# Sample-pair layout for the interaction operands: pair buffers, tail transposes and the dense-feature load

A Trainium2 kernel in raw Bass, reviewed for correctness before it was run.

## The reference

~~~python
import numpy as np
import jax
import jax.numpy as jnp
def _softmax(x, axis=-1):
    return jax.nn.softmax(x, axis=axis)
def _gelu(x):
    return jax.nn.gelu(x, approximate=True)
def _silu(x):
    return jax.nn.silu(x)
def _sigmoid(x):
    return jax.nn.sigmoid(x)
def _layernorm(x, axis=-1, eps=1e-05):
    m = jnp.mean(x, axis=axis, keepdims=True)
    v = jnp.var(x, axis=axis, keepdims=True)
    return (x - m) / jnp.sqrt(v + eps)
def _scatter_add(tgt, idx, src, axis=0):
    return tgt.at[idx].add(src)
def _segment_sum(src, seg, n):
    return jax.ops.segment_sum(src, seg, n)
kernel_name = 'mk_rec_standalone_d1_rec_r8_9939aa'
def setup_inputs(seed: int=0):
    np.random.seed(seed)
    _w = jnp.asarray
    def _rec_inputs():
        import jax
        import jax.numpy as jnp
        _rk = jax.random.key(seed)
        r_x_dense = -0.00338568 + 1.0005 * jax.random.normal(jax.random.fold_in(_rk, 1), (1024, 13), jnp.float32)
        r_x_sparse = jnp.stack([jax.random.randint(jax.random.fold_in(jax.random.fold_in(_rk, 2), 0), (1024,), 6, 49999, jnp.int32), jax.random.randint(jax.random.fold_in(jax.random.fold_in(_rk, 2), 1), (1024,), 4, 49989, jnp.int32), jax.random.randint(jax.random.fold_in(jax.random.fold_in(_rk, 2), 2), (1024,), 0, 49999, jnp.int32), jax.random.randint(jax.random.fold_in(jax.random.fold_in(_rk, 2), 3), (1024,), 0, 49991, jnp.int32), jax.random.randint(jax.random.fold_in(jax.random.fold_in(_rk, 2), 4), (1024,), 1, 49996, jnp.int32), jax.random.randint(jax.random.fold_in(jax.random.fold_in(_rk, 2), 5), (1024,), 1, 6250, jnp.int32), jax.random.randint(jax.random.fold_in(jax.random.fold_in(_rk, 2), 6), (1024,), 0, 49994, jnp.int32), jax.random.randint(jax.random.fold_in(jax.random.fold_in(_rk, 2), 7), (1024,), 6, 49999, jnp.int32), jax.random.randint(jax.random.fold_in(jax.random.fold_in(_rk, 2), 8), (1024,), 0, 6250, jnp.int32), jax.random.randint(jax.random.fold_in(jax.random.fold_in(_rk, 2), 9), (1024,), 5, 49999, jnp.int32), jax.random.randint(jax.random.fold_in(jax.random.fold_in(_rk, 2), 10), (1024,), 2, 49994, jnp.int32), jax.random.randint(jax.random.fold_in(jax.random.fold_in(_rk, 2), 11), (1024,), 5, 49997, jnp.int32), jax.random.randint(jax.random.fold_in(jax.random.fold_in(_rk, 2), 12), (1024,), 0, 49999, jnp.int32), jax.random.randint(jax.random.fold_in(jax.random.fold_in(_rk, 2), 13), (1024,), 1, 49998, jnp.int32), jax.random.randint(jax.random.fold_in(jax.random.fold_in(_rk, 2), 14), (1024,), 1, 49994, jnp.int32), jax.random.randint(jax.random.fold_in(jax.random.fold_in(_rk, 2), 15), (1024,), 2, 6250, jnp.int32), jax.random.randint(jax.random.fold_in(jax.random.fold_in(_rk, 2), 16), (1024,), 4, 49999, jnp.int32), jax.random.randint(jax.random.fold_in(jax.random.fold_in(_rk, 2), 17), (1024,), 0, 6250, jnp.int32), jax.random.randint(jax.random.fold_in(jax.random.fold_in(_rk, 2), 18), (1024,), 1, 49998, jnp.int32), jax.random.randint(jax.random.fold_in(jax.random.fold_in(_rk, 2), 19), (1024,), 1, 49998, jnp.int32), jax.random.randint(jax.random.fold_in(jax.random.fold_in(_rk, 2), 20), (1024,), 2, 49998, jnp.int32), jax.random.randint(jax.random.fold_in(jax.random.fold_in(_rk, 2), 21), (1024,), 2, 49995, jnp.int32), jax.random.randint(jax.random.fold_in(jax.random.fold_in(_rk, 2), 22), (1024,), 3, 49998, jnp.int32), jax.random.randint(jax.random.fold_in(jax.random.fold_in(_rk, 2), 23), (1024,), 2, 49997, jnp.int32), jax.random.randint(jax.random.fold_in(jax.random.fold_in(_rk, 2), 24), (1024,), 9, 6250, jnp.int32), jax.random.randint(jax.random.fold_in(jax.random.fold_in(_rk, 2), 25), (1024,), 2, 49993, jnp.int32)], axis=1)
        return (r_x_dense, r_x_sparse)
    r_x_dense, r_x_sparse = _rec_inputs()
    def _L0_rec_setup():
        import jax, jax.numpy as jnp
        import numpy as np
        N_DENSE = 13
        N_FIELDS = 26
        VOCAB = 6250
        K = 64
        BATCH = 2048
        HID = N_FIELDS * (N_FIELDS - 1) // 2 + N_FIELDS * K + N_DENSE
        key = jax.random.key(seed)
        ks = jax.random.split(key, 7)
        x_dense = jax.random.normal(ks[0], (BATCH, N_DENSE), dtype=jnp.float32)
        x_sparse = jax.random.randint(ks[1], (BATCH, N_FIELDS), 0, VOCAB)
        lim_e = np.sqrt(6.0 / (VOCAB + K))
        emb_tables = jax.random.uniform(ks[2], (N_FIELDS, VOCAB, K), minval=-lim_e, maxval=lim_e, dtype=jnp.float32)
        lim1 = np.sqrt(1.0 / HID)
        w1 = jax.random.uniform(ks[3], (HID, HID), minval=-lim1, maxval=lim1, dtype=jnp.float32)
        b1 = jax.random.uniform(ks[4], (HID,), minval=-lim1, maxval=lim1, dtype=jnp.float32)
        w2 = jax.random.uniform(ks[5], (HID, 1), minval=-lim1, maxval=lim1, dtype=jnp.float32)
        b2 = jax.random.uniform(ks[6], (1,), minval=-lim1, maxval=lim1, dtype=jnp.float32)
        return {'x_dense': x_dense, 'x_sparse': x_sparse, 'emb_tables': emb_tables, 'w1': w1, 'b1': b1, 'w2': w2, 'b2': b2}
    _L0_rec_all = _L0_rec_setup()
    _L0_rec_in = {k: v for k, v in _L0_rec_all.items() if k in ('emb_tables', 'w1', 'b1', 'w2', 'b2')}
    del _L0_rec_all
    return {'r_x_dense': r_x_dense, 'r_x_sparse': r_x_sparse, 'L0_rec_emb_tables': _L0_rec_in['emb_tables'], 'L0_rec_w1': _L0_rec_in['w1'], 'L0_rec_b1': _L0_rec_in['b1'], 'L0_rec_w2': _L0_rec_in['w2'], 'L0_rec_b2': _L0_rec_in['b2']}
def reference(r_x_dense, r_x_sparse, L0_rec_emb_tables, L0_rec_w1, L0_rec_b1, L0_rec_w2, L0_rec_b2):
    import jax
    import jax.numpy as jnp
    def _L0_rec_ref(x_dense, x_sparse, emb_tables, w1, b1, w2, b2):
        import jax, jax.numpy as jnp
        import numpy as np
        N_DENSE = 13
        N_FIELDS = 26
        VOCAB = 6250
        K = 64
        BATCH = 2048
        HID = N_FIELDS * (N_FIELDS - 1) // 2 + N_FIELDS * K + N_DENSE
        B = x_dense.shape[0]
        field_idx = jnp.arange(N_FIELDS)
        sparse_embed = emb_tables[field_idx[None, :], x_sparse]
        z = sparse_embed.reshape(B, N_FIELDS * K)
        gram = jnp.einsum('bik,bjk->bij', sparse_embed, sparse_embed)
        iu, ju = jnp.triu_indices(N_FIELDS, k=1)
        inner = gram[:, iu, ju]
        dnn_in = jnp.concatenate([x_dense, z, inner], axis=-1)
        h = jax.nn.relu(dnn_in @ w1 + b1)
        out = jax.nn.sigmoid(h @ w2 + b2)
        return out
    y = _L0_rec_ref(r_x_dense, r_x_sparse, L0_rec_emb_tables, L0_rec_w1, L0_rec_b1, L0_rec_w2, L0_rec_b2)
    return y
_drawn_inputs = setup_inputs
def setup_inputs(seed=0):
    import zlib
    import numpy as np
    out = dict(_drawn_inputs(seed))
    spreads = {}
    factors = {'r_x_dense': 5.385,
     'L0_rec_emb_tables': 8.0,
     'L0_rec_w1': 6.286,
     'L0_rec_b1': 8.0,
     'L0_rec_w2': 7.992}
    for name, (base, spread) in spreads.items():
        noise = np.random.default_rng([zlib.crc32(name.encode()), seed]).standard_normal(out[name].shape)
        drawn = base * np.exp(spread * noise) if base else spread * noise
        out[name] = jnp.asarray(drawn.astype(out[name].dtype))
    for name, factor in factors.items():
        out[name] = (out[name] * factor).astype(out[name].dtype)
    return out
~~~

## The kernel before

This version passed the check below.

~~~python
import concourse.bass as bass
from concourse import mybir
from contextlib import ExitStack
def product_interaction_mlp_kernel(nc, x_dense, x_sparse, emb, w1, b1, w2, b2, out):
    fp32 = mybir.dt.float32
    f32r = mybir.dt.float32r
    i32 = mybir.dt.int32
    ALU = mybir.AluOpType
    ACT = mybir.ActivationFunctionType
    AX = mybir.AxisListType
    P = 128
    BATCH, DENSE = x_dense.shape
    FIELDS, VOCAB, K = emb.shape
    HID = w1.shape[0]
    TILES = BATCH // P
    GROUP = 2
    PAIRS = FIELDS * (FIELDS - 1) // 2
    FP = FIELDS // 2
    TAIL = PAIRS + DENSE + 1
    TT = -(-TAIL // P)
    KT = FP + TT
    LAST = TAIL - (TT - 1) * P
    HALVES = 2
    CW = [502, 500]
    HW = sum(CW)
    HSTEP = HID - HW
    CHUNKS = 4
    COL = [h * HSTEP + o for h in range(HALVES) for o in (0, CW[0])]
    WIDTH = CW * HALVES
    WIDE = 3
    EARLY_PAIRS = 2
    JOINT = [[(0, 1), (1, 1), (2, 2), (4, 2), (6, 2), (8, 2), (10, 2), (12, 1)], [(0, 2), (2, 2), (4, 2), (6, 2), (8, 2), (10, 2), (12, 1)]]
    BATCHES = [(0, 3), (3, 4), (7, 4), (11, FP - 11)]
    PARTS_OF = [(0, 7), (7, FP - 7)]
    QUAD = 32
    SIDES = 4
    APART = P // SIDES
    GB = 4
    GBANKS = APART // GB
    WARM_UP = 36
    XS = 4
    LEAD = 4
    TAIL_AFTER = {(1, 0, 9): [(0, 1)], (1, 0, 11): [(0, 0)], (2, 0, 4): [(1, 0)]}
    TURN, BATCH_OF = [], {}
    def add_turn(pair, h, ks, kind):
        TURN.append((ks, [3, 2] if h and pair == 0 else [2 * h, 2 * h + 1],
                     [GROUP * pair, GROUP * pair + 1], kind))
    for q, (first, n) in enumerate(JOINT[0]):
        for h in (1, 0):
            for k in range(first, first + n):
                BATCH_OF[len(TURN)] = q
                add_turn(0, h, [k], "Z")
    for pair in range(1, TILES // GROUP):
        for h in range(HALVES):
            split = pair == 1 and h == 0
            for k in range(FP if split else KT):
                add_turn(pair, h, [k], "Z" if split else "F")
                for tail_of in TAIL_AFTER.get((pair, h, k), []):
                    add_turn(tail_of[0], tail_of[1], list(range(FP, KT)), "E")
    TURNS = len(TURN)
    PIECE = [(u, k) for u in range(TURNS) for k in TURN[u][0]]
    PIECES = len(PIECE)
    FIRST_PIECE = [PIECE.index((u, TURN[u][0][0])) for u in range(TURNS)]
    def sum_in(u, t, c):
        kind = TURN[u][3]
        if kind == "Z" and c == WIDE:
            return ("C", t, BATCH_OF[u])
        return (kind, t, c)
    def sums_of(u):
        _, cs, tiles, kind = TURN[u]
        return [sum_in(u, t, c) for c in cs for t in tiles]
    LAST_OF, FIRST_OF = {}, {}
    for u in range(TURNS):
        for s in sums_of(u):
            LAST_OF[s] = u
            FIRST_OF.setdefault(s, u)
    CLOSED = [s for u in range(TURNS) for s in sums_of(u) if LAST_OF[s] == u]
    SUMS = [s for s in CLOSED if s[0] in "EF"]
    ZSUMS = [s for s in CLOSED if s[0] == "Z" or s[0] == "C" and s[2] == 0]
    ADDED = [s for s in CLOSED if s[0] == "E" or s[0] == "C" and s[2] > 0]
    SIGNALLED = [s for s in CLOSED if s != sums_of(LAST_OF[s])[-1]]
    def kept(t, c):
        return GROUP * c + t % GROUP
    PLAN = {
        ('J', 0): [-1.0, 0.0, 2.0, 6.0, 10.0, 14.0, 18.0, 22.0],
        ('J', 1): [25.0, 26.5, 28.2, 30.5, 32.5, 35.7, 37.5],
        ('O', 0): [13.3, 23.5],
        ('G', 0): [25.7, 25.7, 26.2, 26.2, 26.7, 26.7, 27.2, 27.2],
        ('R', 0): [28.0],
        ('X', 0): [32.5],
        ('O', 1): [27.8, 28.6],
        ('G', 1): [30.5, 30.5, 31.0, 31.6, 31.6, 31.6, 32.0, 33.0],
        ('R', 1): [33.1],
        ('X', 1): [35.0],
        ('O', 2): [36.9, 38.6],
        ('G', 2): [40.9, 40.9, 40.9, 40.9, 41.1, 41.1, 41.1, 41.1],
        ('R', 2): [43.5],
        ('X', 2): [46.0],
        ('O', 3): [44.3, 44.6],
        ('G', 3): [48.4, 48.4, 49.4, 49.4, 50.4, 50.4, 51.4, 51.4],
        ('R', 3): [51.5],
        ('X', 3): [53.0],
        ('T', 4): [52.0, 52.3, 54.7, 55.7],
        ('O', 4): [57.6, 59.1],
        ('G', 4): [61.2, 61.2, 61.7, 62.0, 62.2, 62.2, 62.7, 62.7],
        ('R', 4): [64.0],
        ('X', 4): [66.0],
        ('T', 5): [54.5, 54.5, 54.5, 56.5],
        ('O', 5): [63.6, 64.1],
        ('G', 5): [66.7, 66.7, 67.0, 67.0, 67.2, 67.2, 67.7, 67.7],
        ('R', 5): [69.0],
        ('X', 5): [70.3],
        ('T', 6): [83.0, 84.0, 85.0, 86.0],
        ('O', 6): [89.0, 91.9],
        ('G', 6): [93.2, 93.2, 93.4, 93.4, 93.6, 93.6, 93.8, 93.8],
        ('R', 6): [94.2],
        ('X', 6): [96.0],
        ('T', 7): [85.0, 85.5, 85.5, 86.0],
        ('O', 7): [94.6, 95.9],
        ('G', 7): [98.7, 98.7, 98.7, 98.7, 99.2, 99.2, 99.7, 99.7],
        ('R', 7): [102.0],
        ('X', 7): [102.5],
    }
    WARM = [(23.9, 2)]
    KINDS = "JTOGRXW"
    plan = [(int(10 * u + 0.5), KINDS.index(kind), t, q, kind)
            for (kind, t), places in PLAN.items() for q, u in enumerate(places)]
    plan += [(int(10 * u + 0.5), KINDS.index("W"), i, n, "W") for i, (u, n) in enumerate(WARM)]
    EARLY, LATE = {}, {}
    for u, _, t, q, kind in sorted(plan):
        (EARLY if u % 10 < 5 else LATE).setdefault(u // 10, []).append((kind, t, q))
    FIRST = -1
    ORDER = [e for u in range(FIRST, TURNS) for e in EARLY.get(u, []) + LATE.get(u, [])]
    UNIT = {e: u for u in range(FIRST, TURNS) for e in EARLY.get(u, []) + LATE.get(u, [])}
    def count(kinds, event):
        return sum(e[0] in kinds for e in ORDER[:ORDER.index(event) + 1])
    BANKS = 8
    SEATS = [[] for _ in range(BANKS)]
    SEAT = {}
    def sit(who, b):
        SEATS[b].append(who)
        SEAT[who] = b
    wide_turns = len(BATCH_OF)
    seen = {}
    for u in range(FIRST, TURNS):
        sides = [6, 7] if u < wide_turns else [4, 5, 6, 7]
        here = [s for s in sums_of(u) if FIRST_OF[s] == u] if u >= 0 else []
        for who in here + EARLY.get(u, []) + LATE.get(u, []):
            kind, t, c = who
            if kind in "OR":
                continue
            if kind == "Z":
                b = GROUP * c + t % GROUP
            elif kind == "F":
                b = GROUP * (c % 2) + t % GROUP
            else:
                b = min(sides, key=lambda n: seen.get(n, n - BANKS))
            sit(who, b)
            seen[b] = len(SEAT)
    def seated_before(who):
        seats = SEATS[SEAT[who]]
        n = seats.index(who)
        return seats[n - 1] if n else None
    def slices_of(event):
        kind, t, q = event
        if kind == "J":
            first, n = JOINT[t][q]
            return [(GROUP * t + b, k) for b in range(GROUP) for k in range(first, first + n)]
        first, n = BATCHES[q]
        return [(t, k) for k in range(first, first + n)]
    def slices_event(t, k):
        if t < GROUP * EARLY_PAIRS:
            return next(("J", t // GROUP, q) for q, (first, n) in enumerate(JOINT[t // GROUP]) if first <= k < first + n)
        return next(("T", t, q) for q, (first, n) in enumerate(BATCHES) if first <= k < first + n)
    def placed(q, s):
        quad = (APART * s + GB * q) // QUAD
        m0 = GB * q % QUAD
        return slice(QUAD * quad, QUAD * (quad + 1)), slice(m0, m0 + GB)
    SPL = 6
    RAW = 3
    def turns_before(m):
        return PIECE[m - SPL][0] + 1 if m >= SPL else 0
    def by_act(t):
        return (0, 1, 2, 4, 5, 6) if t < 4 else (0, 2, 4, 6)
    def act_banks(t, q):
        return sum(len(by_act(b)) for b in range(t)) + sum(g <= q for g in by_act(t))
    def dve_banks(t, q):
        return GBANKS * t + q + 1 - act_banks(t, q)
    ACT_COPIES = (0, 1, 2, 3)
    emb_rows = emb.rearrange("f v k -> (f v) k")
    def row_of(i):
        return sum(FIELDS - 1 - m for m in range(i))
    with ExitStack() as ctx:
        def sb(name, shape, dt):
            return ctx.enter_context(nc.sbuf_tensor(name, shape, dt))
        def sem(name):
            return ctx.enter_context(nc.semaphore(name))
        idx = sb("idx", [P, TILES, FIELDS], i32)
        ident = sb("ident", [P, P], fp32)
        dense = sb("dense", [P, TILES, DENSE], fp32)
        w2b = sb("w2b", [P, HALVES, HW], fp32)
        b2b = sb("b2b", [TILES, 1], fp32)
        z = sb("z", [P, 2, FIELDS * K], fp32)
        x_hi = sb("x_hi", [P, XS, KT, P], f32r)
        x_lo = sb("x_lo", [P, XS, KT, P], f32r)
        pair_u = sb("pair_u", [P, APART, SIDES, QUAD], f32r)
        pair_v = sb("pair_v", [P, APART, SIDES, QUAD], f32r)
        gram = sb("gram", [P, QUAD, FIELDS], fp32)
        square = sb("square", [P, FIELDS, QUAD], fp32)
        wrap = gram[:].bitcast(i32).rearrange("p (t m) f -> p t (m f)", t=QUAD)[:, 0:TILES, :]
        base = square[:].bitcast(i32).rearrange("p f m -> p (f m)").rearrange("p (t f) -> p t f", f=FIELDS)[:, 0:TILES, :]
        tail = sb("tail", [P, TT * P], fp32)
        w_raw = sb("w_raw", [P, RAW, HW], fp32)
        w_hi = sb("w_hi", [P, SPL, HW], f32r)
        w_lo = sb("w_lo", [P, SPL, HW], f32r)
        zpart = sb("zpart", [P, GROUP * CHUNKS, CW[0]], fp32)
        weighed = sb("weighed", [P, 2, CW[0]], mybir.dt.bfloat16)
        parts = sb("parts", [P, TILES * CHUNKS], fp32)
        logits = sb("logits", [P, TILES], fp32)
        y = sb("y", [TILES, P], fp32)
        ps = [ctx.enter_context(nc.psum_tensor(f"ps{j}", [P, 512], fp32)) for j in range(BANKS)]
        idx_in = sem("idx_in")
        idx_rest = sem("idx_rest")
        dense_in = sem("dense_in")
        w2_in = sem("w2_in")
        b2_in = sem("b2_in")
        w_in = [sem(f"w_in{j}") for j in range(RAW)]
        base_done = sem("base_done")
        ident_zero = sem("ident_zero")
        ident_done = sem("ident_done")
        idx_step = sem("idx_step")
        idx_done = sem("idx_done")
        w2_zero = sem("w2_zero")
        gathered_j = [sem(f"gathered_j{q}") for q in range(max(len(js) for js in JOINT))]
        gathered = [[sem(f"gathered{z}_{q}") for q in range(len(BATCHES))] for z in range(2)]
        transposed = sem("transposed")
        x_hi_done = sem("x_hi_done")
        x_lo_done = sem("x_lo_done")
        pairs_act = sem("pairs_act")
        pairs_dve = sem("pairs_dve")
        gram_made = sem("gram_made")
        gram_act = sem("gram_act")
        gram_dve = sem("gram_dve")
        pad_zero = sem("pad_zero")
        turned = sem("turned")
        tail_done = sem("tail_done")
        w_hi_done = sem("w_hi_done")
        w_lo_done = sem("w_lo_done")
        w_used = sem("w_used")
        sum_made = sem("sum_made")
        zpart_done = sem("zpart_done")
        added = sem("added")
        weighed_done = sem("weighed_done")
        sum_done = sem("sum_done")
        y_made = sem("y_made")
        y_done = sem("y_done")
        out_done = sem("out_done")
        block = ctx.enter_context(nc.Block())
        def ahead(u):
            return [m for m in range(2, PIECES) if max(PIECE[m][0] - LEAD, turns_before(m) - 1, 0) == u]
        def bank(event):
            return ps[SEAT[event]]
        def wanted(t, q, s):
            of = bank(("G", t, q))[QUAD * s:QUAD * (s + 1), :].rearrange("p (m c) -> p m c", c=P)
            of = of[:, :, QUAD * s:QUAD * (s + 1)].rearrange("p m (r k) -> p m r k", r=2)
            rows, at = placed(q, s)
            return gram[rows, at, :].rearrange("p m (k r) -> p m r k", r=2), of[:, :, :, 0:FP]
        def raw_count(m):
            return 16 * sum(4 if PIECE[i][1] == KT - 1 else 1 for i in range(m % RAW, m + 1, RAW))
        def piece(w, slots, m):
            return w[0:LAST if PIECE[m][1] == KT - 1 else P, m % slots, :]
        def sum_ended(engine, s):
            if s in SIGNALLED:
                engine.wait_ge(sum_made, SIGNALLED.index(s) + 1)
            else:
                engine.wait_ge(w_used, LAST_OF[s] + 1)
        @block.sync
        def _(sp):
            by_tile = x_sparse.rearrange("(t p) f -> p t f", p=P)
            sp.dma_start(idx[:, 0:GROUP, :], by_tile[:, 0:GROUP, :]).then_inc(idx_in, 16)
            def load_piece(m):
                (u, k), slot = PIECE[m], m % RAW
                lo = min(COL[c] for c in TURN[u][1])
                cols = slice(lo, lo + HW)
                if m >= RAW:
                    sp.wait_ge(w_lo_done, m - RAW + 1)
                if k < KT - 1:
                    r = DENSE + P * k
                    sp.dma_start(w_raw[:, slot, :], w1[r:r + P, cols]).then_inc(w_in[slot], 16)
                else:
                    n = PAIRS - (TT - 1) * P
                    for a, z in ((0, n // 16 * 16), (n // 16 * 16, n)):
                        sp.dma_start(w_raw[a:z, slot, :], w1[HID - n + a:HID - n + z, cols]).then_inc(w_in[slot], 16)
                    sp.dma_start(w_raw[n:n + DENSE, slot, :], w1[0:DENSE, cols]).then_inc(w_in[slot], 16)
                    sp.dma_start(w_raw[n + DENSE:LAST, slot, :],
                                 b1[cols].unsqueeze(0)).then_inc(w_in[slot], 16)
            load_piece(0)
            sp.dma_start(idx[:, GROUP:TILES, :], by_tile[:, GROUP:TILES, :]).then_inc(idx_rest, 16)
            for m in range(1, 6):
                load_piece(m)
            sp.dma_start(dense[:], x_dense.rearrange("(t p) d -> p t d", p=P)).then_inc(dense_in, 16)
            sp.wait_ge(w2_zero, 1)
            for h in range(HALVES):
                o = 2 if h else 0
                sp.dma_start(w2b[:, h, o:HW],
                             w2[h * HSTEP + o:h * HSTEP + HW, :].rearrange("n o -> o n")
                             .broadcast_to([P, HW - o])).then_inc(w2_in, 16)
            sp.dma_start(b2b[:], b2.unsqueeze(0).broadcast_to([TILES, 1])).then_inc(b2_in, 16)
            for m in range(6, PIECES):
                load_piece(m)
            sp.wait_ge(y_done, 1)
            sp.dma_start(out.rearrange("(t p) o -> t (p o)", p=P), y[:]).then_inc(out_done, 16)
            sp.wait_ge(out_done, 16)
        @block.gpsimd
        def _(pool):
            nc.gpsimd.iota(base[:], pattern=[[0, TILES], [VOCAB, FIELDS]], base=0,
                           channel_multiplier=0).then_inc(base_done, 1)
            nc.gpsimd.memset(ident[:], 0.0).then_inc(ident_zero, 1)
            pool.wait_ge(ident_zero, 1)
            nc.gpsimd.affine_select(out=ident[:], in_=ident[:], compare_op=ALU.not_equal, fill=1.0, base=0,
                                    pattern=[[-1, P]], channel_multiplier=1).then_inc(ident_done, 1)
            def gather(t, k, done):
                for f in (2 * k, 2 * k + 1):
                    pool.indirect_dma_start(
                        out=z[:, t % 2, K * f:K * (f + 1)], out_offset=None, in_=emb_rows,
                        in_offset=bass.IndirectOffsetOnAxis(ap=idx[:, t, f:f + 1], axis=0),
                    ).then_inc(done, 16)
            pool.wait_ge(idx_done, 1)
            for pair in range(EARLY_PAIRS):
                if pair == 1:
                    pool.wait_ge(idx_done, 2)
                for q, (first, n) in enumerate(JOINT[pair]):
                    if pair:
                        pool.wait_ge(transposed, count("JTX", slices_event(GROUP * (pair - 1), first + n - 1)))
                    for k in range(first, first + n):
                        for b in range(GROUP):
                            gather(GROUP * pair + b, k, gathered_j[q])
            for t in range(GROUP * EARLY_PAIRS, TILES):
                for q, (first, n) in enumerate(BATCHES):
                    pool.wait_ge(transposed, count("JTX", slices_event(t - GROUP, first + n - 1)))
                    for k in range(first, first + n):
                        gather(t, k, gathered[t % 2][q])
        @block.tensor
        def _(pe):
            def bank_free(who):
                before = seated_before(who)
                if before is None:
                    return
                kind, t, q = before
                if kind == "G" and q in by_act(t):
                    pe.wait_ge(gram_act, act_banks(t, q))
                elif kind == "G":
                    pe.wait_ge(gram_dve, dve_banks(t, q))
                elif kind in "JTX":
                    pe.wait_ge(x_lo_done, count("JTX", before))
                elif kind == "Z" or kind == "C" and q == 0:
                    pe.wait_ge(zpart_done, ZSUMS.index(before) + 1)
                elif kind in "CE":
                    pe.wait_ge(added, ADDED.index(before) + 1)
                elif kind == "F":
                    pe.wait_ge(weighed_done, SUMS.index(before) + 1)
            def keep_warm(t, n):
                bank_free(("W", t, n))
                for _ in range(n):
                    nc.tensor.matmul(bank(("W", t, n))[:, 0:P], ident[:], ident[:], start=True, stop=True)
            def transpose_z(event):
                kind, t, q = event
                slices = slices_of(event)
                if kind == "J":
                    pe.wait_ge(gathered_j[q], 16 * 2 * GROUP * sum(js[q][1] for js in JOINT[:t + 1]))
                else:
                    pe.wait_ge(gathered[t % 2][q], 16 * 2 * len(slices) * (t // GROUP - EARLY_PAIRS + 1))
                bank_free(event)
                for j, (b, k) in enumerate(slices):
                    last = nc.tensor.transpose(bank(event)[:, P * j:P * (j + 1)],
                                               z[:, b % 2, P * k:P * (k + 1)], ident[:])
                last.then_inc(transposed, 1)
            def pair_products(t, q):
                if q == 0:
                    if t == 0:
                        pe.wait_ge(pad_zero, 1)
                    pe.wait_ge(pairs_act, len(PARTS_OF) * (t + 1))
                    pe.wait_ge(pairs_dve, len(PARTS_OF) * (t + 1))
                bank_free(("G", t, q))
                for g in range(GB):
                    last = nc.tensor.matmul(
                        bank(("G", t, q))[:, P * g:P * (g + 1)],
                        pair_u[:, GB * q + g, :, :].rearrange("p s f -> p (s f)"),
                        pair_v[:, GB * q + g, :, :].rearrange("p s f -> p (s f)"), start=True, stop=True)
                last.then_inc(gram_made, 1)
            def transpose_tail(t):
                pe.wait_ge(tail_done, t + 1)
                bank_free(("X", t, 0))
                for j in range(TT):
                    last = nc.tensor.transpose(bank(("X", t, 0))[:, P * j:P * (j + 1)],
                                               tail[:, P * j:P * (j + 1)], ident[:])
                last.then_inc(transposed, 1)
            def multiply(m):
                ks, cs, tiles, kind = TURN[m]
                lo = min(COL[c] for c in cs)
                def wait_x(done, t, k):
                    if k < FP and k == slices_of(slices_event(t, k))[0][1]:
                        pe.wait_ge(done, count("JTX", slices_event(t, k)))
                    if k == FP:
                        pe.wait_ge(done, count("JTX", ("X", t, 0)))
                def rows(k):
                    return slice(0, LAST if k == KT - 1 else P)
                def into(c, t):
                    return ps[SEAT[sum_in(m, t, c)]][:, 0:WIDTH[c]]
                def of_w(w, c, k):
                    slot, at = (FIRST_PIECE[m] + ks.index(k)) % SPL, COL[c] - lo
                    return w[rows(k), slot, at:at + WIDTH[c]]
                def high_parts(c, t, k):
                    s = sum_in(m, t, c)
                    first = FIRST_OF[s] == m and k == ks[0]
                    if first:
                        bank_free(s)
                    wait_x(x_hi_done, t, k)
                    hi = x_hi[rows(k), t % XS, k, :]
                    nc.tensor.matmul(into(c, t), hi, of_w(w_hi, c, k), start=first, stop=False)
                    nc.tensor.matmul(into(c, t), hi, of_w(w_lo, c, k), start=False, stop=False)
                def low_part(c, t, k):
                    s = sum_in(m, t, c)
                    end = LAST_OF[s] == m and k == ks[-1]
                    wait_x(x_lo_done, t, k)
                    last = nc.tensor.matmul(into(c, t), x_lo[rows(k), t % XS, k, :], of_w(w_hi, c, k), start=False,
                                            stop=end)
                    if end and s in SIGNALLED:
                        last.then_inc(sum_made, 1)
                    return last
                pe.wait_ge(w_hi_done, FIRST_PIECE[m] + len(ks))
                pe.wait_ge(w_lo_done, FIRST_PIECE[m] + len(ks))
                if LAST_OF[sums_of(m)[0]] == m or LAST_OF[sums_of(m)[-1]] == m:
                    for c in cs:
                        for t in tiles:
                            for k in ks:
                                high_parts(c, t, k)
                                last = low_part(c, t, k)
                else:
                    for c in cs:
                        for t in tiles:
                            high_parts(c, t, ks[0])
                    for c in cs:
                        for t in tiles:
                            last = low_part(c, t, ks[0])
                last.then_inc(w_used, 1)
            PARTS = {"J": lambda t, q: transpose_z(("J", t, q)), "T": lambda t, q: transpose_z(("T", t, q)),
                     "G": pair_products, "R": lambda t, q: None,
                     "X": lambda t, _: transpose_tail(t), "O": lambda t, q: None, "W": keep_warm}
            pe.wait_ge(ident_done, 1)
            for _ in range(WARM_UP):
                nc.tensor.matmul(ps[BANKS - 1][:, 0:P], ident[:], ident[:], start=True, stop=True)
            for u in range(FIRST, TURNS):
                if u >= 0:
                    multiply(u)
                for kind, t, q in EARLY.get(u, []) + LATE.get(u, []):
                    PARTS[kind](t, q)
            pe.wait_ge(sum_done, 1)
            nc.tensor.transpose(ps[BANKS - 1][0:TILES, 0:P], logits[:], ident[:]).then_inc(y_made, 1)
        @block.scalar
        def _(act):
            def split_piece(m):
                act.wait_ge(w_in[m % RAW], raw_count(m))
                if turns_before(m):
                    act.wait_ge(w_used, turns_before(m))
                nc.scalar.copy(piece(w_hi, SPL, m), piece(w_raw, RAW, m)).then_inc(w_hi_done, 1)
            def high_z(event):
                kind, t, _ = event
                slices = slices_of(event)
                act.wait_ge(transposed, count("JTX", event))
                (t, k), n = slices[0], slices[-1][1] - slices[0][1] + 1
                b = GROUP if kind == "J" else 1
                nc.scalar.copy(x_hi[:, t % XS:t % XS + b, k:k + n, :],
                               bank(event)[:, 0:b * n * P].rearrange("p (t k b) -> p t k b", t=b, b=P)
                               ).then_inc(x_hi_done, 1)
            def pair_operands(t, q):
                first, n = PARTS_OF[q]
                if q == 0 and t >= 1:
                    act.wait_ge(gram_made, GBANKS * t)
                act.wait_ge(x_hi_done, count("JTX", slices_event(t, first + n - 1)))
                for par in range(2):
                    high = x_hi[K * par:K * (par + 1), t % XS, first:first + n, :].rearrange(
                        "p f (s m) -> p f s m", s=SIDES)
                    at = QUAD // 2 * par + first
                    nc.scalar.copy(pair_u[0:K, :, :, at:at + n].rearrange("p m s f -> p f s m"), high)
                    if t in ACT_COPIES:
                        nc.scalar.copy(pair_v[K:2 * K, :, :, at:at + n].rearrange("p m s f -> p f s m"), high)
                    last = nc.scalar.mul(pair_v[0:K, :, :, at:at + n].rearrange("p m s f -> p f s m"),
                                         high.bitcast(fp32), 0.5)
                last.then_inc(pairs_act, 1)
            def read_pairs(t, q):
                if q in by_act(t):
                    if q == by_act(t)[0] and t >= 1:
                        act.wait_ge(turned, t)
                    act.wait_ge(gram_made, GBANKS * t + q + 1)
                    for s in range(SIDES):
                        to, of = wanted(t, q, s)
                        last = nc.scalar.copy(to, of)
                    last.then_inc(gram_act, 1)
            def high_tail(t):
                act.wait_ge(transposed, count("JTX", ("X", t, 0)))
                nc.scalar.copy(x_hi[:, t % XS, FP:KT, :].rearrange("p k b -> p (k b)"),
                               bank(("X", t, 0))[:, 0:TT * P]).then_inc(x_hi_done, 1)
            def keep_z_part(s):
                kind, t, c = s
                c = WIDE if kind == "C" else c
                sum_ended(act, s)
                if kind == "Z" and t >= GROUP:
                    act.wait_ge(weighed_done, SUMS.index(("E", t - GROUP, c)) + 1)
                nc.scalar.copy(zpart[:, kept(t, c), 0:WIDTH[c]], ps[SEAT[s]][:, 0:WIDTH[c]]
                               ).then_inc(zpart_done, 1)
            PARTS = {"J": lambda t, q: high_z(("J", t, q)), "T": lambda t, q: high_z(("T", t, q)),
                     "O": pair_operands, "G": read_pairs, "R": lambda t, q: None,
                     "W": lambda t, q: None,
                     "X": lambda t, _: high_tail(t)}
            for m in range(2):
                split_piece(m)
            for u in range(FIRST, TURNS):
                for s in ZSUMS:
                    if LAST_OF[s] == u:
                        keep_z_part(s)
                for kind, t, q in EARLY.get(u, []):
                    PARTS[kind](t, q)
                for m in ahead(u):
                    split_piece(m)
                for kind, t, q in LATE.get(u, []):
                    PARTS[kind](t, q)
            act.wait_ge(b2_in, 16)
            act.wait_ge(y_made, 1)
            nc.scalar.activation(y[:], ps[BANKS - 1][0:TILES, 0:P], ACT.Sigmoid, bias=b2b[:]).then_inc(y_done, 1)
        @block.vector
        def _(dve):
            def make_rows(tiles, loaded, step):
                dve.wait_ge(loaded, 16)
                i, w = idx[:, tiles, :], wrap[:, tiles, :]
                nc.vector.tensor_scalar(w, i, 0, VOCAB, ALU.is_lt, ALU.mult).then_inc(idx_step, 1)
                dve.wait_ge(idx_step, step + 1)
                nc.vector.tensor_tensor(i, i, w, ALU.add).then_inc(idx_step, 1)
                dve.wait_ge(idx_step, step + 2)
                nc.vector.tensor_scalar(i, i, VOCAB - 1, 0, ALU.min, ALU.max).then_inc(idx_step, 1)
                dve.wait_ge(idx_step, step + 3)
                dve.wait_ge(base_done, 1)
                nc.vector.tensor_tensor(i, i, base[:, tiles, :], ALU.add).then_inc(idx_done, 1)
            make_rows(slice(0, GROUP), idx_in, 0)
            nc.vector.memset(tail[:, TAIL:TT * P], 0.0)
            nc.vector.memset(tail[:, TAIL - 1:TAIL], 1.0)
            nc.vector.memset(w2b[:, 1, 0:2], 0.0).then_inc(w2_zero, 1)
            def split_piece(m):
                dve.wait_ge(w_hi_done, m + 1)
                nc.vector.tensor_tensor(piece(w_lo, SPL, m), piece(w_raw, RAW, m),
                                        piece(w_hi, SPL, m), ALU.subtract).then_inc(w_lo_done, 1)
            def low_z(event):
                kind, t, _ = event
                slices = slices_of(event)
                dve.wait_ge(x_hi_done, count("JTX", event))
                (t, k), n = slices[0], slices[-1][1] - slices[0][1] + 1
                b = GROUP if kind == "J" else 1
                nc.vector.tensor_tensor(x_lo[:, t % XS:t % XS + b, k:k + n, :],
                                        bank(event)[:, 0:b * n * P].rearrange("p (t k b) -> p t k b", t=b, b=P),
                                        x_hi[:, t % XS:t % XS + b, k:k + n, :],
                                        ALU.subtract).then_inc(x_lo_done, 1)
            def pair_operands(t, q):
                first, n = PARTS_OF[q]
                if q == 0 and t >= 1:
                    dve.wait_ge(gram_made, GBANKS * t)
                dve.wait_ge(x_lo_done, count("JTX", slices_event(t, first + n - 1)))
                for par in range(2):
                    at = QUAD // 2 * par + first
                    for pairs, x in ((pair_u, x_lo), (pair_v, x_hi))[0:1 if t in ACT_COPIES else 2]:
                        last = nc.vector.tensor_copy(
                            pairs[K:2 * K, :, :, at:at + n].rearrange("p m s f -> p f s m"),
                            x[K * par:K * (par + 1), t % XS, first:first + n, :].rearrange(
                                "p f (s m) -> p f s m", s=SIDES))
                last.then_inc(pairs_dve, 1)
            def read_pairs(t, q):
                if q not in by_act(t):
                    if t >= 1:
                        dve.wait_ge(turned, t)
                    dve.wait_ge(gram_made, GBANKS * t + q + 1)
                    for s in range(SIDES):
                        to, of = wanted(t, q, s)
                        last = nc.vector.tensor_copy(to, of)
                    last.then_inc(gram_dve, 1)
            def make_tail(t):
                if t == 0:
                    dve.wait_ge(dense_in, 16)
                dve.wait_ge(gram_act, act_banks(t, GBANKS - 1))
                dve.wait_ge(gram_dve, dve_banks(t, GBANKS - 1))
                nc.vector.transpose(square[:].rearrange("p j (k r) -> p j r k", r=2),
                                    gram[:].rearrange("p (r m) j -> p j r m", r=2)).then_inc(turned, 1)
                nc.vector.tensor_copy(tail[:, PAIRS:PAIRS + DENSE], dense[:, t, :])
                dve.wait_ge(turned, t + 1)
                for i in range(FIELDS - 1):
                    last = nc.vector.tensor_tensor(tail[:, row_of(i):row_of(i + 1)],
                                                   square[:, i, i + 1:FIELDS],
                                                   square[:, i + 1:FIELDS, i], ALU.add)
                last.then_inc(tail_done, 1)
            def low_tail(t):
                flat = "p k b -> p (k b)"
                dve.wait_ge(x_hi_done, count("JTX", ("X", t, 0)))
                nc.vector.tensor_tensor(x_lo[:, t % XS, FP:KT, :].rearrange(flat),
                                        bank(("X", t, 0))[:, 0:TT * P],
                                        x_hi[:, t % XS, FP:KT, :].rearrange(flat),
                                        ALU.subtract).then_inc(x_lo_done, 1)
            def add_kept(s):
                kind, t, c = s
                c = WIDE if kind == "C" else c
                whole = zpart[:, kept(t, c), 0:WIDTH[c]]
                if kind == "C" and s[2] > 1 or kind == "E" and c == WIDE:
                    before = ("C", t, (s[2] if kind == "C" else len(JOINT[0])) - 1)
                    dve.wait_ge(added, ADDED.index(before) + 1)
                else:
                    dve.wait_ge(zpart_done, ZSUMS.index(("C", t, 0) if kind == "C" else ("Z", t, c)) + 1)
                sum_ended(dve, s)
                nc.vector.tensor_tensor(whole, ps[SEAT[s]][:, 0:WIDTH[c]], whole, ALU.add).then_inc(added, 1)
                return whole
            def second_layer(s):
                kind, t, c = s
                n = SUMS.index(s)
                if n == 0:
                    dve.wait_ge(w2_in, 32)
                if kind == "E":
                    acc = add_kept(s)
                    dve.wait_ge(added, ADDED.index(s) + 1)
                else:
                    acc = ps[SEAT[s]][:, 0:WIDTH[c]]
                    sum_ended(dve, s)
                if n >= 2:
                    dve.wait_ge(weighed_done, n - 1)
                at = CW[0] * (c % 2)
                nc.vector.scalar_tensor_tensor(
                    out=weighed[:, n % 2, 0:WIDTH[c]], in0=acc, scalar=0.0,
                    in1=w2b[:, c // 2, at:at + WIDTH[c]], op0=ALU.max, op1=ALU.mult,
                    accum_out=parts[:, CHUNKS * t + c:CHUNKS * t + c + 1]).then_inc(weighed_done, 1)
            PARTS = {"J": lambda t, q: low_z(("J", t, q)), "T": lambda t, q: low_z(("T", t, q)),
                     "O": pair_operands, "G": read_pairs, "R": lambda t, _: make_tail(t),
                     "W": lambda t, q: None,
                     "X": lambda t, _: low_tail(t)}
            split_piece(0)
            for pairs in (pair_u, pair_v):
                pads = pairs[:].bitcast(fp32).rearrange("p m s (r k) -> p (m s) r k", r=2)
                last = nc.vector.memset(pads[:, :, :, FP:], 0.0)
            last.then_inc(pad_zero, 1)
            split_piece(1)
            make_rows(slice(GROUP, TILES), idx_rest, 3)
            for u in range(FIRST, TURNS):
                for s in CLOSED:
                    if LAST_OF[s] == u and s in SUMS:
                        second_layer(s)
                    elif LAST_OF[s] == u and s in ADDED:
                        add_kept(s)
                for kind, t, q in EARLY.get(u, []):
                    PARTS[kind](t, q)
                for m in ahead(u):
                    split_piece(m)
                for kind, t, q in LATE.get(u, []):
                    PARTS[kind](t, q)
            dve.wait_ge(weighed_done, len(SUMS))
            nc.vector.tensor_reduce(out=logits[:], in_=parts[:].rearrange("p (t c) -> p t c", c=CHUNKS),
                                    axis=AX.X, op=ALU.add).then_inc(sum_done, 1)
_INS = ['r_x_dense', 'r_x_sparse', 'L0_rec_emb_tables', 'L0_rec_w1', 'L0_rec_b1', 'L0_rec_w2', 'L0_rec_b2']
_OUTS = [((1024, 1), 'float32')]
def kernel(**inputs):
    import numpy as _np
    import concourse.bacc as _bacc
    from concourse import mybir as _mybir
    from concourse.bass_utils import run_bass_kernel_spmd as _run
    nc = _bacc.Bacc("TRN2", target_bir_lowering=False, num_devices=1)
    arrays, args = {}, []
    for name in _INS:
        a = _np.ascontiguousarray(inputs[name])
        arrays[f"in_{name}_dram"] = a
        args.append(nc.dram_tensor(f"in_{name}_dram", a.shape, _mybir.dt.from_np(a.dtype), kind="ExternalInput").ap())
    for i, (shape, dtype) in enumerate(_OUTS):
        dt = _mybir.dt.from_np(_np.dtype(dtype))
        args.append(nc.dram_tensor(f"out_{i}_dram", shape, dt, kind="ExternalOutput").ap())
    product_interaction_mlp_kernel(nc, *args)
    r = _run(nc, [arrays], core_ids=[0])
    return r.results[0]["out_0_dram"]
~~~

## The change

The pair operands `pair_u` and `pair_v` are re-laid so that two neighbouring samples sit side by side in memory. The ScalarE and VectorE copies that fill them then write contiguous 8-byte pairs instead of isolated words. The interaction tail therefore comes out with its samples permuted over partitions. The dense features are loaded in that same permutation by eight DMAs, issued later in the weight stream, and the PE transpose of the tail writes its columns back in natural sample order.

~~~diff
--- before.py
+++ after.py
@@ -186,8 +186,10 @@
         return sum(len(by_act(b)) for b in range(t)) + sum(g <= q for g in by_act(t))
     def dve_banks(t, q):
         return GBANKS * t + q + 1 - act_banks(t, q)
     ACT_COPIES = (0, 1, 2, 3)
+    two = "p a s f b -> p f (a s) b"
+    sorted_rows = "p (a s b) -> p s a b"
     emb_rows = emb.rearrange("f v k -> (f v) k")
     def row_of(i):
         return sum(FIELDS - 1 - m for m in range(i))
     with ExitStack() as ctx:
@@ -202,10 +204,10 @@
         b2b = sb("b2b", [TILES, 1], fp32)
         z = sb("z", [P, 2, FIELDS * K], fp32)
         x_hi = sb("x_hi", [P, XS, KT, P], f32r)
         x_lo = sb("x_lo", [P, XS, KT, P], f32r)
-        pair_u = sb("pair_u", [P, APART, SIDES, QUAD], f32r)
-        pair_v = sb("pair_v", [P, APART, SIDES, QUAD], f32r)
+        pair_u = sb("pair_u", [P, APART // 2, SIDES, QUAD, 2], f32r)
+        pair_v = sb("pair_v", [P, APART // 2, SIDES, QUAD, 2], f32r)
         gram = sb("gram", [P, QUAD, FIELDS], fp32)
         square = sb("square", [P, FIELDS, QUAD], fp32)
         wrap = gram[:].bitcast(i32).rearrange("p (t m) f -> p t (m f)", t=QUAD)[:, 0:TILES, :]
         base = square[:].bitcast(i32).rearrange("p f m -> p (f m)").rearrange("p (t f) -> p t f", f=FIELDS)[:, 0:TILES, :]
@@ -297,17 +299,22 @@
             load_piece(0)
             sp.dma_start(idx[:, GROUP:TILES, :], by_tile[:, GROUP:TILES, :]).then_inc(idx_rest, 16)
             for m in range(1, 6):
                 load_piece(m)
-            sp.dma_start(dense[:], x_dense.rearrange("(t p) d -> p t d", p=P)).then_inc(dense_in, 16)
             sp.wait_ge(w2_zero, 1)
             for h in range(HALVES):
                 o = 2 if h else 0
                 sp.dma_start(w2b[:, h, o:HW],
                              w2[h * HSTEP + o:h * HSTEP + HW, :].rearrange("n o -> o n")
                              .broadcast_to([P, HW - o])).then_inc(w2_in, 16)
             sp.dma_start(b2b[:], b2.unsqueeze(0).broadcast_to([TILES, 1])).then_inc(b2_in, 16)
             for m in range(6, PIECES):
+                if m == 14:
+                    for b in range(2):
+                        for s in range(SIDES):
+                            sp.dma_start(dense[APART * s + b:APART * (s + 1):2, :, :],
+                                         x_dense.rearrange("(t a s b) d -> s b a t d", a=APART // 2, s=SIDES, b=2)[s, b]
+                                         ).then_inc(dense_in, 16)
                 load_piece(m)
             sp.wait_ge(y_done, 1)
             sp.dma_start(out.rearrange("(t p) o -> t (p o)", p=P), y[:]).then_inc(out_done, 16)
             sp.wait_ge(out_done, 16)
@@ -382,18 +389,19 @@
                     pe.wait_ge(pairs_act, len(PARTS_OF) * (t + 1))
                     pe.wait_ge(pairs_dve, len(PARTS_OF) * (t + 1))
                 bank_free(("G", t, q))
                 for g in range(GB):
+                    row = GB * q + g
                     last = nc.tensor.matmul(
                         bank(("G", t, q))[:, P * g:P * (g + 1)],
-                        pair_u[:, GB * q + g, :, :].rearrange("p s f -> p (s f)"),
-                        pair_v[:, GB * q + g, :, :].rearrange("p s f -> p (s f)"), start=True, stop=True)
+                        pair_u[:, row // 2, :, :, row % 2].rearrange("p s f -> p (s f)"),
+                        pair_v[:, row // 2, :, :, row % 2].rearrange("p s f -> p (s f)"), start=True, stop=True)
                 last.then_inc(gram_made, 1)
             def transpose_tail(t):
                 pe.wait_ge(tail_done, t + 1)
                 bank_free(("X", t, 0))
                 for j in range(TT):
-                    last = nc.tensor.transpose(bank(("X", t, 0))[:, P * j:P * (j + 1)],
+                    last = nc.tensor.transpose(bank(("X", t, 0))[:, P * j:P * (j + 1)].rearrange(sorted_rows, s=SIDES, b=2),
                                                tail[:, P * j:P * (j + 1)], ident[:])
                 last.then_inc(transposed, 1)
             def multiply(m):
                 ks, cs, tiles, kind = TURN[m]
@@ -479,14 +487,14 @@
                     act.wait_ge(gram_made, GBANKS * t)
                 act.wait_ge(x_hi_done, count("JTX", slices_event(t, first + n - 1)))
                 for par in range(2):
                     high = x_hi[K * par:K * (par + 1), t % XS, first:first + n, :].rearrange(
-                        "p f (s m) -> p f s m", s=SIDES)
+                        "p f (g b) -> p f g b", b=2)
                     at = QUAD // 2 * par + first
-                    nc.scalar.copy(pair_u[0:K, :, :, at:at + n].rearrange("p m s f -> p f s m"), high)
+                    nc.scalar.copy(pair_u[0:K, :, :, at:at + n, :].rearrange(two), high)
                     if t in ACT_COPIES:
-                        nc.scalar.copy(pair_v[K:2 * K, :, :, at:at + n].rearrange("p m s f -> p f s m"), high)
-                    last = nc.scalar.mul(pair_v[0:K, :, :, at:at + n].rearrange("p m s f -> p f s m"),
+                        nc.scalar.copy(pair_v[K:2 * K, :, :, at:at + n, :].rearrange(two), high)
+                    last = nc.scalar.mul(pair_v[0:K, :, :, at:at + n, :].rearrange(two),
                                          high.bitcast(fp32), 0.5)
                 last.then_inc(pairs_act, 1)
             def read_pairs(t, q):
                 if q in by_act(t):
@@ -499,9 +507,10 @@
                     last.then_inc(gram_act, 1)
             def high_tail(t):
                 act.wait_ge(transposed, count("JTX", ("X", t, 0)))
                 nc.scalar.copy(x_hi[:, t % XS, FP:KT, :].rearrange("p k b -> p (k b)"),
-                               bank(("X", t, 0))[:, 0:TT * P]).then_inc(x_hi_done, 1)
+                               bank(("X", t, 0))[:, 0:TT * P]
+                               ).then_inc(x_hi_done, 1)
             def keep_z_part(s):
                 kind, t, c = s
                 c = WIDE if kind == "C" else c
                 sum_ended(act, s)
@@ -567,11 +576,11 @@
                 for par in range(2):
                     at = QUAD // 2 * par + first
                     for pairs, x in ((pair_u, x_lo), (pair_v, x_hi))[0:1 if t in ACT_COPIES else 2]:
                         last = nc.vector.tensor_copy(
-                            pairs[K:2 * K, :, :, at:at + n].rearrange("p m s f -> p f s m"),
+                            pairs[K:2 * K, :, :, at:at + n, :].rearrange(two),
                             x[K * par:K * (par + 1), t % XS, first:first + n, :].rearrange(
-                                "p f (s m) -> p f s m", s=SIDES))
+                                "p f (g b) -> p f g b", b=2))
                 last.then_inc(pairs_dve, 1)
             def read_pairs(t, q):
                 if q not in by_act(t):
                     if t >= 1:
@@ -582,26 +591,27 @@
                         last = nc.vector.tensor_copy(to, of)
                     last.then_inc(gram_dve, 1)
             def make_tail(t):
                 if t == 0:
-                    dve.wait_ge(dense_in, 16)
+                    dve.wait_ge(dense_in, 16 * 2 * SIDES)
                 dve.wait_ge(gram_act, act_banks(t, GBANKS - 1))
                 dve.wait_ge(gram_dve, dve_banks(t, GBANKS - 1))
                 nc.vector.transpose(square[:].rearrange("p j (k r) -> p j r k", r=2),
                                     gram[:].rearrange("p (r m) j -> p j r m", r=2)).then_inc(turned, 1)
+                if t >= 1:
+                    dve.wait_ge(transposed, count("JTX", ("X", t - 1, 0)))
                 nc.vector.tensor_copy(tail[:, PAIRS:PAIRS + DENSE], dense[:, t, :])
                 dve.wait_ge(turned, t + 1)
                 for i in range(FIELDS - 1):
                     last = nc.vector.tensor_tensor(tail[:, row_of(i):row_of(i + 1)],
                                                    square[:, i, i + 1:FIELDS],
                                                    square[:, i + 1:FIELDS, i], ALU.add)
                 last.then_inc(tail_done, 1)
             def low_tail(t):
-                flat = "p k b -> p (k b)"
                 dve.wait_ge(x_hi_done, count("JTX", ("X", t, 0)))
-                nc.vector.tensor_tensor(x_lo[:, t % XS, FP:KT, :].rearrange(flat),
+                nc.vector.tensor_tensor(x_lo[:, t % XS, FP:KT, :].rearrange("p k b -> p (k b)"),
                                         bank(("X", t, 0))[:, 0:TT * P],
-                                        x_hi[:, t % XS, FP:KT, :].rearrange(flat),
+                                        x_hi[:, t % XS, FP:KT, :].rearrange("p k b -> p (k b)"),
                                         ALU.subtract).then_inc(x_lo_done, 1)
             def add_kept(s):
                 kind, t, c = s
                 c = WIDE if kind == "C" else c
@@ -637,10 +647,10 @@
                      "W": lambda t, q: None,
                      "X": lambda t, _: low_tail(t)}
             split_piece(0)
             for pairs in (pair_u, pair_v):
-                pads = pairs[:].bitcast(fp32).rearrange("p m s (r k) -> p (m s) r k", r=2)
-                last = nc.vector.memset(pads[:, :, :, FP:], 0.0)
+                pads = pairs[:].bitcast(fp32).rearrange("p a s (r k) b -> p (a s) r (k b)", r=2)
+                last = nc.vector.memset(pads[:, :, :, 2 * FP:], 0.0)
             last.then_inc(pad_zero, 1)
             split_piece(1)
             make_rows(slice(GROUP, TILES), idx_rest, 3)
             for u in range(FIRST, TURNS):
~~~

## The check

The check is the build for the chip, then a run in the instruction-level simulator with its race detector on. The run must end, and the outputs must be finite and agree with the reference within bounds. The ways it can end:

A. it passes
B. a data race: two accesses to the same memory (SBUF, PSUM or DRAM) that nothing orders, a PSUM bank conflict among them
C. a semaphore race: a wait that different increments can meet, or an increment or clear that is not ordered with a wait and can change what the wait sees
D. deadlock or hang: instructions wait on each other for ever, whether the build finds the cycle, the simulator stops, or the run times out
E. NaN or inf turns up in an output or on the way
F. wrong values: finite, but they differ from the reference by more than the check allows
G. a read of memory that was never written or still holds another tile's data, or an access out of bounds
H. the build refuses the kernel: no space, an operand or instruction that the hardware rules do not allow, or a check of the builder such as low-precision accumulation
I. the chip stops the program with an error

## The review, before the run

**Sample permutation (riskiest for values).**
- The copies read x as `"p f (g b) -> p f g b"` and write `"p a s f b -> p f (a s) b"`. With g = 4a + s, slot (a, s, b) holds sample 8a + 2s + b.
- Strides are a = 256, s = 64, f = 2, b = 1, so `(a s)` merges to 64 steps of 64. Both sides have shape [64, n, 64, 2].
- The product for `row = GB * q + g` reads a = row // 2, b = row % 2. Its `(s f)` merges to 128 elements of step 2.
- `wanted` and `placed` are unchanged and put that row at m = row of quadrant s. After the 32×32 VectorE transpose, partition 32s + 2a + b holds sample 8a + 2s + b.
- `sorted_rows` sends transpose column n = 32s + 2a + b to bank column 8a + 2s + b. The view iterates s, a, b, in the order of n, so x_hi and x_lo tail columns are back in natural order.

**Dense.**
- `dense[APART * s + b:APART * (s + 1):2]` names 16 partitions, 32s + b + 2a. The source `[s, b]` gives row 128t + 8a + 2s + b, the same permutation.
- The four s and two b cover all 128 partitions and all tiles, so nothing is left unwritten.
- The ones and zero columns of `tail` are equal in every partition and need no reorder.

**Semaphores.**
- Eight DMAs of 16 give 128, and the wait is `16 * 2 * SIDES` = 128. Only the full total meets it.
- The DMAs are issued at m == 14, after `load_piece(13)`, which needs `w_lo_done` ≥ 11. VectorE reaches `make_tail(0)` at unit 28, long after those splits. There is no cycle.
- The new wait on `transposed` in `make_tail` names X(t-1). PE issues that before G(t, 7) for every t: X0 at 32.5 against 33.0, X4 at 66.0 against 67.7, X6 at 96.0 against 99.7. The `gram_act` and `gram_dve` waits just above already require G(t, 7), so the new wait cannot block. It also orders the reuse of `tail` explicitly.
- `pairs_act` and `pairs_dve` still rise by two per tile.

**Reuse and races.**
- Refilling pair_u and pair_v waits for `gram_made` ≥ `GBANKS * t` on both engines.
- ScalarE and VectorE write disjoint partition halves, or different buffers. For t ≥ 4 VectorE takes pair_v's upper half, as before.
- The DMAs for b = 0 and b = 1 interleave partitions but share none. A detector that tracked only partition ranges would complain. The earlier code already has interleaved strided accesses: the J writes of x_hi span two tiles while PE reads other slices.

**Uninitialised reads.**
- Pads: `(k b)` is 32 wide and `2 * FP:` covers k = 13..15 for both b, in both r halves.
- Data covers k = 0..12, in parts of 7 and 6. Every element the products read is written.

**PSUM.**
- Three tail transposes fill 384 of 512 columns, and each covers its 128 columns exactly.
- `bank_free` and the seats are unchanged. The transpose is fp32, so the pairing rule for 1- and 2-byte transposes that the Trainium skill's PSUM page gives does not apply.

**Operand rules (least trusted).**
- The float32r products now read both operands at step 2, and the transpose output has three free dimensions (4, 16, 2). The even widths 502 and 500 hint at some pairing rule for float32r. The count here is 128, which is even, and the output stays contiguous.
- None of the rules at hand forbids a stepped PE read in the free dimension.
- The partition step of 2 appears only on a DMA, in dim 0. The Trainium skill's SBUF page asks for one-row steps only of compute engines.
- Copies use three free dimensions, as before.

**Numerics.** The half-product plus low-part scheme is unchanged.

The place that deserves the least trust is the step-2 float32r operand in `pair_products`.

Chances: A 77, B 4, C 1, D 2, E 1, F 4, G 2, H 8, I 1.
Forecast: A

## The result

The version passed the check. It also gave the right result on a Trainium2 chip.

## Which parts matter

Each of these was run through the same check:

- the change without its part at lines 301 to 310 (from `sp.dma_start(dense[:], x_dense.rearrange("(t p) d -> p t d", p=P)).the`) of the kernel before: deadlocked ("DeadlockException: Deadlock detected! / simulate(): machine quiescent with 14 timeline(s) still parked — deadlock: /   core 0 I-127: parked on SemWait { wait: SyncWait { sync_type: semaphore, id: 142, ant_name: Some("w_lo_done"), wait_mode: sem_ge_imm, wait_value: Some(33), wait_reg: None }, receive_overhead_ns: 0 }")
- the change without its part at lines 386 to 395 (from `last = nc.tensor.matmul(`) of the kernel before: was refused by the build ("ValueError: Input dims and shape must have the same length. input_dims = [["p"], ["s"], ["f"]], input_shape = [128, 4, 32, 2] /   line 686, in kernel: product_interaction_mlp_kernel(nc, *args) /   line 350, in product_interaction_mlp_kernel: @block.tensor")
- the change without its part at lines 591 to 642 (from `nc.vector.tensor_copy(tail[:, PAIRS:PAIRS + DENSE], dense[:, t, :])`) of the kernel before: was refused by the build ("ValueError: Input dims and shape must have the same length. input_dims = [["p"], ["m"], ["s"], ["r", "k"]], input_shape = [128, 16, 4, 32, 2] /   line 686, in kernel: product_interaction_mlp_kernel(nc, *args) /   line 540, in product_interaction_mlp_kernel: @block.vector")

## Why

**Sample order.**
- The fill copies pair `"p f (g b) -> p f g b"` with `two = "p a s f b -> p f (a s) b"`. With g = 4a + s, slot (a, s, b) holds sample 8a + 2s + b.
- The product for `row = GB * q + g` takes a = `row // 2` and b = `row % 2`. `placed` still puts that row in quadrant s, so after the transpose into `square` partition 32s + 2a + b carries sample 8a + 2s + b.
- The dense DMAs use the same map: `dense[APART * s + b:APART * (s + 1):2, :, :]` receives `[s, b]` of `"(t a s b) d -> s b a t d"`. The ones and zero columns of `tail` are alike in every partition.
- `sorted_rows` sends transpose column 32s + 2a + b to bank column 8a + 2s + b. The tail slices of `x_hi` and `x_lo` are therefore in natural order, like the embedding slices they are summed with.
- A permutation on only one of these sides would mix samples with finite numbers. That slip was not run alone.

**`dense_in`.**
- Eight DMAs add 16 each, and `dve.wait_ge(dense_in, 16 * 2 * SIDES)` asks for 128.
- The run without the DMA part keeps one DMA, so the total stops at 16, and it deadlocked. The printed waiter is on `w_lo_done` at 33.
- In SP's order that is `load_piece(35)`, since 35 - RAW + 1 = 33. PE asks for the same count before turn 32, but it stops by turn 30, whose k = 4 needs the `x_lo` of J(1, 2), and VectorE takes J(1, 2) after R of tile 0. In VectorE's order, R of tile 0 stands at 28.0 and so in `EARLY` of unit 28. `ahead(28)`, which holds piece 32, follows it.
- Pieces 0 to 31 are split by then, so the count is 32. SP waits for VectorE, and VectorE stands before split 32 in `make_tail(0)`. VectorE's own line is not printed, but the numbers fit that place, and `dense_in` is the only semaphore whose increments that run changed.

**Where the DMAs stand in SP's stream.**
- At `m == 14`, SP has passed `load_piece(13)`, which needs 11 splits, all ahead of `make_tail(0)`.
- By the same count `m == 35` would still work, because `load_piece(34)` needs 32. `m == 36` would close a cycle. Neither was run.

**Reuse of `tail`.**
- The new wait on `transposed` for X(t-1) cannot block: PE issues X(t-1) before G(t, 7), and the gram waits above it already need G(t, 7).
- It adds no order that was missing. In VectorE's plan X(t-1) precedes R(t) for every tile. `low_tail(t - 1)` waits for `x_hi_done`, and ScalarE raises that only after waiting for the same transpose.

**Pair buffers.**
- Refill waits on `gram_made` at `GBANKS * t` on both engines, as before.
- The pad memset covers `2 * FP:` of a 32-wide `(k b)`, which is k = 13 to 15 for both b. The two copy parts cover k = 0 to 12.

**Operand rules.** The build accepted the step-2 float32r operands and the stepped transpose output.

**Not settled.** The other two runs were refused because a view written for the old 4-D buffers met the new 5-D ones. They show only that those views must change with the allocation. `sorted_rows` and the new wait were never removed alone, so their roles rest on the code.

## On a chip

Little is left open on correctness here, since the result reports the right output on a Trainium2 chip. Speed is open: the Trainium skill's SBUF and PSUM pages describe penalties for accesses that leave a cacheline, and no timing is shown for the step-2 matmul operands or the stepped transpose output.

## The review in hindsight

The forecast was right. The deciding steps were tracing one map, sample 8a + 2s + b, through the fill copies, the products, the dense DMAs and `sorted_rows`, and adding up `dense_in` to 128. The run that deadlocked with the DMA part left out bears out the second.

The place named as least trusted, the step-2 float32r operand, was accepted by the build and computed correctly.

Two steps could have been tighter. On the new `transposed` wait the review says it "orders the reuse of `tail` explicitly" without noting that VectorE's own `low_tail(t - 1)` already implied that order. On the DMA placement it says "VectorE reaches `make_tail(0)` at unit 28, long after those splits" and gives no limit. Counting the splits before unit 28 gives 32, and with it the last place in SP's loop that, by this count, closes no cycle.

## What to carry to other kernels

When one DMA becomes several on the same semaphore, recompute the wait as the sum of all increments; a mismatch here stopped the whole kernel, and the printed waiter was on a different semaphore and engine.
When a load moves later in an in-order queue, count what the queue waits for in front of it against what the consumer produces before it needs the load.
When a buffer's layout changes, follow one index map through every writer and reader and back to natural order; the builder refused views of the wrong rank here, but a rank check does not compare sample order.
